# A change to a kernel

A Trainium2 kernel in raw Bass for eight cores. Each change is traced through the code before it is run; then its result is given, and at the end why.

## The inputs

From the reference program:

~~~python
kernel_name = 'mk_seq_postln_d1_jaxref_1024_541b17'
~~~

The reference program's inputs, by name, type and shape, before any split over the cores:

~~~text
L0_attn_x: float32 [8, 2048, 1024]
L0_attn_ln1_g: float32 [1024]
L0_attn_ln1_b: float32 [1024]
L0_attn_Wk: float32 [1024, 1024]
L0_attn_Wv: float32 [1024, 1024]
L0_attn_Wr: float32 [1024, 1024]
L0_attn_Wo: float32 [1024, 1024]
L0_attn_time_decay: float32 [1024]
L0_attn_time_first: float32 [1024]
L0_attn_mix_k: float32 [1024]
L0_attn_mix_v: float32 [1024]
L0_attn_mix_r: float32 [1024]
L0_attn_ln2_g: float32 [1024]
L0_attn_ln2_b: float32 [1024]
L0_attn_Wfk: float32 [1024, 4096]
L0_attn_Wfv: float32 [4096, 1024]
L0_attn_Wfr: float32 [1024, 1024]
L0_ffn_W_experts: float32 [8, 1024, 1024]
L0_ffn_b_experts: float32 [8, 1024]
L0_ffn_W_router: float32 [8, 1024]
L0_ffn_b_router: float32 [8]
~~~

## The kernel

This version passes the check below. Parts that the changes do not touch are left out, as marked.

~~~python
import numpy as np
import concourse.bass as bass
import concourse.mybir as mybir
from concourse.bass_utils import run_bass_kernel_spmd
F32 = mybir.dt.float32
BF16 = mybir.dt.bfloat16
I32 = mybir.dt.int32
U32 = mybir.dt.uint32
ALU = mybir.AluOpType
ACT = mybir.ActivationFunctionType
AX = mybir.AxisListType
D = 1024
NT = 8
L = 2048
C = 512
NC = L // C
NG = L // 128
F = 4096
E = 8
LNEPS = 1e-5
WKVEPS = 1e-8
ACT_SET_LN_EXP = 6
HT = 22
NTILE = 2 * HT
GA = 12
NA = 6
ROWW = 1552
XBO = 1024
XBW = ROWW - XBO
XGR = 6
XTR = 3
YOR = 5
NW = 5 * NC
def build_nc():
    nc = bass.Bass("TRN2", target_bir_lowering=False)
    def din(name, shape):
        return nc.dram_tensor(name, shape, F32, kind="ExternalInput").ap()
    def dint(name, shape, dt):
        return nc.dram_tensor(name, shape, dt, kind="Internal").ap()
    x_h = din("x", [L, D])
    Wk_h = din("Wk", [D, D])
    Wv_h = din("Wv", [D, D])
    Wr_h = din("Wr", [D, D])
    Wo_h = din("Wo", [D, D])
    Wfk_h = din("Wfk", [D, F])
    Wfv_h = din("Wfv", [F, D])
    Wfr_h = din("Wfr", [D, D])
    WexpT_h = din("WexpT", [E, D, D])
    cols_h = din("cols", [128, 9 * NT])
    wrt_h = din("wrt", [128, NT * E])
    bexp_h = din("b_experts", [E, D])
    brouter_h = din("b_router", [1, E])
    out_h = nc.dram_tensor("out", [L, D], F32, kind="ExternalOutput").ap()
    x2_hbm = dint("x2_hbm", [L, D], F32)
    z2_hbm = dint("z2_hbm", [L, D], BF16)
    row_hbm = dint("row_hbm", [L, ROWW], F32)
    xb_hbm = dint("xb_hbm", [L, XBW], F32)
    y_hbm = dint("y_hbm", [L, D], F32)
    wfk_b = dint("wfk_b", [D, F], BF16)
    wfv_b = dint("wfv_b", [F, D], BF16)
    wfr_b = dint("wfr_b", [D, D], BF16)
    wexp_b = dint("wexp_b", [E, D, D], BF16)
    MB = 17536
    CAP = 211808
    A0 = 12288
    cur = [0]
    def size_of(shape, dtype):
        return int(np.prod(shape[1:])) * (2 if dtype == BF16 else 4)
    def const_at(name, shape, dtype):
        off = cur[0]
        cur[0] = (off + size_of(shape, dtype) + 31) & ~31
        assert cur[0] <= A0, (name, cur[0])
        return nc.alloc_sbuf_tensor_at(name, shape, dtype, offset=MB + off)
    def at(name, shape, dtype, off):
        assert A0 + off + size_of(shape, dtype) <= CAP, (name, off)
        return nc.alloc_sbuf_tensor_at(name, shape, dtype, offset=MB + A0 + off)
# ... lines 77 to 84 left out
    ident_f = const_at("ident_f", [128, 128], F32)
    ident_b = const_at("ident_b", [128, 128], BF16)
    tri_b = const_at("tri_b", [128, 128], BF16)
    ones_b = const_at("ones_b", [128, 128], BF16)
# ... lines 89 to 92 left out
    carB = const_at("carB", [128, NT], F32)
    st = [const_at(f"st{i}", [128, 12], F32) for i in range(2)]
    mv = [const_at(f"mv{i}", [128, 2], F32) for i in range(2)]
    ngm = [const_at(f"ngm{i}", [128, 1], F32) for i in range(2)]
    rs = [const_at(f"rs{i}", [128, 2], F32) for i in range(2)]
    st2 = [const_at(f"stb{i}", [128, 12], F32) for i in range(2)]
    mv2 = [const_at(f"mvb{i}", [128, 2], F32) for i in range(2)]
# ... lines 100 to 148 left out
    tok_f = const_at("tok_f", [128, HT], F32)
    tok_u = [const_at(f"tok_u{r}", [128, HT], U32) for r in range(2)]
    g1, b1, g2, b2, mk, mvv, mr, td, tf = [cols[:, i * NT:(i + 1) * NT] for i in range(9)]
    Wk_sb = at("Wk_sb", [128, NT * D], BF16, 0)
# ... lines 153 to 160 left out
    XP = C + 2
# ... lines 162 to 169 left out
    xw = [at(f"xw{i}", [128, D], F32, 186400 + 4096 * i) for i in range(2)]
    z2 = [at(f"z2{i}", [128, D], BF16, 194592 + 2048 * i) for i in range(2)]
    Wfv_s = [at(f"Wfv_s{h}", [128, 32 * C], BF16, 32768 * h) for h in range(2)]
    wring = [at("wr0", [128, NT * D], BF16, 65536), at("wr1", [128, NT * D], BF16, 90112)]
    ym = at("ym", [128, NT * C], BF16, 81920)
    z2in = at("z2in", [128, 4 * D], BF16, 106496)
    yn = at("yn", [128, NT * XP], BF16, 114688)
    rr = [at(f"rr{i}", [128, D], BF16, 122912 + 2048 * i) for i in range(4)]
    kk = [at(f"kk{j}", [128, C], BF16, 131104 + 1024 * j) for j in range(32)]
    RB4 = 4 * ROWW
    x3 = [at(f"x3_{i}", [128, ROWW], F32, 163872 + RB4 * i) for i in range(4)]
    x3b = [t.bitcast(BF16)[:, 2 * XBO + 32:2 * ROWW] for t in x3]
    t1 = [at(f"t1_{i}", [128, C], F32, 188704 + 2048 * i) for i in range(2)]
    rrt = t1 + [at("rrt2", [128, C], F32, 192800)]
    xh = t1
    x3T = at("x3T", [128, D], F32, 194848)
    Wxp = [at(f"Wxp{k}", [128, E * D], BF16, 16384 * k) for k in range(NT)]
    KORD = [4, 5, 6, 0, 1, 2, 3, 7]
    XGO = [131104 + RB4 * i for i in range(4)] + [163872, 163872 + RB4]
    xr_ = [at(f"xrow{i}", [128, ROWW], F32, o) for i, o in enumerate(XGO)]
    xg = [t.bitcast(BF16)[:, 2 * XBO + 32:2 * ROWW] for t in xr_]
    xgT = [at(f"xgT{i}", [128, D], BF16, 131104 + 4 * RB4 + 2048 * i) for i in range(XTR)]
    yo = [at(f"yo{i}", [128, D], F32, o) for i, o in enumerate((188704, 192800, 176288, 180384, 184480))]
    bank = [nc.alloc_psum_tensor(f"bank{i}", [128, 512], F32) for i in range(8)]
    Tb = [bank[i].bitcast(BF16) for i in range(2)]
    Tf = [bank[0], bank[1]]
    KB, VB, RB, WB = bank[2], bank[3], bank[4], [bank[6], bank[7]]
    KKB, RRB, FB = [bank[2], bank[3]], [bank[4], bank[5]], [bank[6], bank[7]]
    YB = [[bank[2 + 2 * i], bank[3 + 2 * i]] for i in range(3)]
    def yb(t):
        return YB[2 * (t % 2)] if t < NA else YB[(1, 0, 2)[(t - NA) % 3]]
    def sem(name):
        return nc.alloc_semaphore(name)
    col_ld, wrt_ld, br_ld, bexp_ld = sem("col_ld"), sem("wrt_ld"), sem("br_ld"), sem("bexp_ld")
    const, cdve, ewc = sem("const"), sem("cdve"), sem("ewc")
    wk_ld = [sem(f"wk_ld{h}") for h in range(2)]
    wv_ld = [sem(f"wv_ld{h}") for h in range(2)]
    wr_ld = [sem(f"wr_ld{h}") for h in range(2)]
    wo_ld = sem("wo_ld")
    wfk_ca = [sem(f"wfk_ca{q}") for q in range(4)]
    wfv_ca = [sem(f"wfv_ca{q}") for q in range(4)]
# ... lines 211 to 221 left out
    wev, bn2, z2s = sem("wev"), sem("bn2"), sem("z2s")
    ring_ld = [sem(f"ring_ld{i}") for i in range(2)]
    wfv_ld = [sem(f"wfv_ld{q}") for q in range(4)]
    z2in_ld = sem("z2in_ld")
    s_ld = [sem(f"s_ld{i}") for i in range(4)]
    xh_ld = [sem(f"xh_ld{i}") for i in range(2)]
    ynz, yms, xas = sem("ynz"), sem("yms"), sem("xas")
    kkmm, relu, sq = sem("kkmm"), sem("relu"), sem("sq")
    rrmm, rre, rrs = sem("rrmm"), sem("rre"), sem("rrs")
    ffmm, ffe, x3a, bn3, x3n, x3c = sem("ffmm"), sem("ffe"), sem("x3a"), sem("bn3"), sem("x3n"), sem("x3c")
    row_st = [sem(f"row_st{i}") for i in range(4)]
    lgm, negs, exs = sem("lgm"), sem("negs"), sem("exs")
    rwds, rwtm, rwts, biasm, biase = (
        sem("rwds"), sem("rwtm"), sem("rwts"), sem("biasm"), sem("biase"))
    cums, ohqs, mtm, mts = sem("cums"), sem("ohqs"), sem("mtm"), sem("mts")
    cntm, sels, selm, idxs = sem("cntm"), sem("sels"), sem("selm"), sem("idxs")
    wx_ld = [sem(f"wx_ld{k}") for k in range(NT)]
    xg_ld = [sem(f"xg_ld{i}") for i in range(XGR)]
    yg_ld = [sem(f"yg_ld{i}") for i in range(XGR)]
    xtp, xte, pmm, yev, bn4, lno = sem("xtp"), sem("xte"), sem("pmm"), sem("yev"), sem("bn4"), sem("lno")
    y_st = [sem(f"y_st{i}") for i in range(YOR)]
    o_st = [sem(f"o_st{i}") for i in range(YOR)]
    def rows_of(h, g):
        return h[g * 128:(g + 1) * 128, :]
    def xtile(g):
        return xr[g - 2] if g in (2, 3) else xl[g % 2]
    def xtile_ld(g):
        return (xl_ld[g], 16) if g < 4 else (xl_ld[g % 2], 16 * (g // 2))
    def xnc(d, o, w):
        return xn[:, d * XP + o: d * XP + o + w]
    def ync(d, o, w):
        return yn[:, d * XP + o: d * XP + o + w]
    def blk(t, d):
        return t[:, d * C:(d + 1) * C]
    def wq(t, kt, o, w):
        return t[:, kt * D + o: kt * D + o + w]
    def halves(t, h):
        return t[:, h * C:(h + 1) * C]
    def u_ff(c, d):
        if c == 0:
            return 32 + d
        return 24 + 16 * c + (d if d < 6 else d + 2)
    def u_rt(g, h):
        c, i = g // 4, g % 4
        if c == NC - 1:
            return 40 + 16 * c + 2 * i + h
        return 40 + 16 * c + (6 if i == 0 else 8 + 2 * i) + h
    FFORD = [[(k // 2, k % 2) for k in range(8)]] * (NC - 1) + [
        [(0, 0), (0, 1), (1, 0), (1, 1), (2, 0), (3, 0), (2, 1), (3, 1)]]
    def ff_k(c, k):
        i, h = FFORD[c][k]
        return 4 * c + i, h
    def stages(c, idx):
        if c == NC - 1:
            return [(idx - o, 4 * c + i) for i, o in enumerate((2, 4, 7, 8)) if 0 <= idx - o <= 5]
        out = []
        for i in range(3, -1, -1):
            pos = idx - 2 * i - 2
            if 0 <= pos <= 6 and pos != 3:
                out.append((pos if pos < 3 else pos - 1, 4 * c + i))
        return out
    def lg_bank(g):
        return FB[0] if g < 12 and g % 4 > 1 else KKB[0]
    def mt_bank(g):
        if g == NG - 1:
            return RRB[1], 256
        return FB[1] if g < 12 and g % 4 else KKB[1], 0
    def attn_t(c, d):
        lo = 2 if c == 0 else 0
        if c + 1 < NC and lo <= d < lo + 4:
            return [(c + 1, 2 * (d - lo)), (c + 1, 2 * (d - lo) + 1)]
        return []
    def attn_mix(c, d):
        if c + 1 == NC:
            return []
        if c == 0:
            return [[], [], [0], [1, 2], [3, 4], [5], [6], [7]][d]
        return [[0], [1], [2], [3], [4], [5], [6, 7], []][d]
# ... lines 300 to 303 left out
    def sq_src(h, off, w, n):
        return bass.AP(h.tensor, off, [[w, 128], [128 * w, NT], [1, n]])
    def sq_dst(t, o, n):
        return bass.AP(t, o, [[NT * D, 128], [D, NT], [1, n]])
    def load_xl(e, g):
        if g > 5:
            e.wait_ge(zs, g - 1)
        elif g > 3:
            e.wait_ge(zs, g - 3)
        e.dma_start(xtile(g)[:], rows_of(x_h, g)).then_inc(xtile_ld(g)[0], 16)
    def load_xr(e, g):
        if g > 1:
            e.wait_ge(wev, 2 * (g - 1))
        else:
            e.wait_ge(zs, 3 + g)
        e.dma_start(xr[g % 2][:], rows_of(x_h, g)).then_inc(xr_ld[g % 2], 16)
    def store_x2(e, g):
        e.wait_ge(wev, 2 * (g + 1))
        e.dma_start(rows_of(x2_hbm, g), xw[g % 2][:]).then_inc(x2_st[g % 2], 16)
    def store_z2(e, g):
        e.wait_ge(z2s, g + 1)
        e.dma_start(rows_of(z2_hbm, g), z2[g % 2][:]).then_inc(z2_st[g % 2], 16)
    def load_wfv(e, q, h):
        e.dma_start(bass.AP(Wfv_s[h], q * 8 * C, [[32 * C, 128], [C, 8], [1, C]]),
                    bass.AP(wfv_b.tensor, q * 8 * 128 * D + h * C, [[D, 128], [128 * D, 8], [1, C]])
                    ).then_inc(wfv_ld[q], 16)
# ... lines 330 to 376 left out
    def load_ring(e, w):
# ... lines 378 to 387 left out
        else:
            e.wait_ge(wfr_ca, 16)
            src = sq_src(wfr_b, 0, D, D)
        e.dma_start(sq_dst(wring[w % 2], 0, D), src).then_inc(ring_ld[w % 2], 16)
    def load_s(e, g):
        if g > 3:
            e.wait_ge(row_st[g % 4], 32 * (g // 4))
        e.wait_ge(x2_st[g % 2], 16 * (g // 2 + 1))
        e.dma_start(x3[g % 4][:, 0:D], rows_of(x2_hbm, g)).then_inc(s_ld[g % 4], 16)
    def load_xh(e, g):
        if g % 4 == 0 and g:
            e.wait_ge(x3a, 2 * g)
        for h in range(2):
            n = 2 * g + h
            if n > 1:
                e.wait_ge(xas, n - 1)
            e.dma_start(xh[h][:], x_h[g * 128:(g + 1) * 128, h * C:(h + 1) * C]).then_inc(xh_ld[h], 16)
    def store_row(e, g):
        e.wait_ge(biase, 2 * (g + 1))
        e.dma_start(rows_of(row_hbm, g), x3[g % 4][:]).then_inc(row_st[g % 4], 16)
        e.dma_start(rows_of(xb_hbm, g), x3[g % 4][:, XBO:ROWW]).then_inc(row_st[g % 4], 16)
    def load_z2in(e, c):
        e.wait_ge(tp, u_ff(c - 1, 7) + 1)
        for i in range(2):
            e.wait_ge(z2_st[i], 16 * 2 * (c + 1))
        e.dma_start(bass.AP(z2in, 0, [[4 * D, 128], [D, 4], [1, D]]),
                    bass.AP(z2_hbm.tensor, c * C * D, [[D, 128], [128 * D, 4], [1, D]])).then_inc(z2in_ld, 16)
# ... lines 415 to 440 left out
                load_plane(e, 7, 0, E // 2)
            if c + 1 < NC:
                store_row(e, 4 * c)
    def load_plane(e, k, lo, hi):
        e.dma_start(bass.AP(Wxp[k], lo * D, [[E * D, 128], [D, hi - lo], [1, D]]),
                    bass.AP(wexp_b.tensor, lo * D * D + k * 128 * D, [[D, 128], [D * D, hi - lo], [1, D]])
                    ).then_inc(wx_ld[k], 16)
    def moe_sync(e):
        e.wait_ge(ffmm, 30)
        for k in range(2):
            load_plane(e, k, 0, E)
        e.wait_ge(ffmm, 32)
        for k in range(2, 4):
            load_plane(e, k, 0, E)
        e.wait_ge(ffe, 32)
        load_plane(e, 7, E // 2, E)
        for g in range(12, 16):
            store_row(e, g)
        for i in range(YOR):
            e.wait_ge(o_st[i], 16 * sum(1 for t in range(HT, NTILE) if t % YOR == i))
    def pe_attn_t(e, c, d):
        n = 8 * c + d
        if d == 0:
            e.wait_ge(zs, 4 * (c + 1))
        if n > 1:
            e.wait_ge(te, n - 1)
        for i in range(4):
            m = e.transpose(Tb[n % 2][:, i * 128:(i + 1) * 128], z[i][:, d * 128:(d + 1) * 128], ident_b[:])
        m.then_inc(tp, 1)
    def pe_ff_t(e, c, d):
        n = u_ff(c, d)
        if d == 0:
            e.wait_ge(z2in_ld, 16 * (c + 1))
        e.wait_ge(te, n - 1)
        for i in range(4):
            m = e.transpose(Tb[n % 2][:, i * 128:(i + 1) * 128], z2in[:, i * D + d * 128: i * D + d * 128 + 128],
                            ident_b[:])
        m.then_inc(tp, 1)
    def pe_group(e, out, lhs, rhs, n, s, ready=None):
        for kt in range(n):
            if ready is not None:
                e.wait_ge(ready, kt + 1)
            m = e.matmul(out, lhs(kt), rhs(kt), start=(kt == 0), stop=(kt == n - 1))
        m.then_inc(s, 1)
    def pe_wo(e, c, d):
        n = 8 * c + d
        i, h = d // 2, d % 2
        if d == 0:
            e.wait_ge(ws, 8 * (c + 1))
            if c == 0:
                e.wait_ge(wo_ld, 16)
        if n > 1:
            e.wait_ge(wev, n - 1)
        pe_group(e, WB[h][:], lambda kt: wr_[c % 2][:, kt * C + i * 128: kt * C + i * 128 + 128],
                 lambda kt: wq(Wo_sb, kt, h * C, C), NT, womm)
    def pe_attention(e):
        for d in range(NT):
            pe_attn_t(e, 0, d)
        for c in range(NC):
            par = c % 2
            for d in range(NT):
# ... lines 502 to 506 left out
                if n:
                    e.wait_ge(eks, n)
                pe_group(e, KB[:], lambda kt: wq(Wk_sb, kt, d * 128, 128), lambda kt: blk(xm_k[par], kt), NT, kmm,
                         mixk if n == 0 else None)
                if c == 0 and d % 4 == 0:
                    e.wait_ge(wv_ld[d // 4], 16)
# ... lines 513 to 588 left out
    def pe_ff(e):
        for c in range(NC):
# ... lines 591 to 621 left out
            for k in range(8):
                n = 8 * c + k
                i, h = k // 2, k % 2
                if n > 1:
                    e.wait_ge(rre, n - 1)
                pe_group(e, RRB[h][:], lambda kt: ync(kt, 1 + i * 128, 128), lambda kt: wq(wring[w % 2], kt, h * C, C),
                         NT, rrmm)
            for k in range(8):
# ... lines 630 to 643 left out
                for s, g in stages(c, k):
                    pe_stage(e, s, g)
                if c == NC - 1 and k == 0:
                    pe_select_a(e)
    def pe_select_a(e):
        e.wait_ge(sels, 1)
        e.wait_ge(mts, GA)
        e.wait_ge(rre, 32)
        e.matmul(RRB[1][:, 48:48 + NA], mtab[:, 0:128], sel_a[:], start=True, stop=True)
        e.matmul(RRB[1][0:1, 56:56 + NA], ecol[:], sel_a[:], start=True, stop=True).then_inc(selm, 1)
    def pe_select_b(e):
        e.wait_ge(sels, 2)
        e.wait_ge(mts, NG)
        e.matmul(RRB[1][:, 64:64 + HT - NA], mtab[:, 0:128], sel_0[:], start=True, stop=True)
        e.matmul(RRB[1][:, 88:88 + HT], mtab[:, 128:256], sel_1[:], start=True, stop=True)
        e.matmul(RRB[1][0:1, 256:256 + HT - NA], ecol[:], sel_0[:], start=True, stop=True)
        e.matmul(RRB[1][0:1, 288:288 + HT], ecol[:], sel_1[:], start=True, stop=True).then_inc(selm, 1)
    def pe_xt(e, t):
        e.wait_ge(xg_ld[t % XGR], 16 * (t // XGR + 1))
        if t > 1:
            e.wait_ge(xte, t - 1)
        for kt in range(NT):
            m = e.transpose(Tb[t % 2][:, kt * 128:(kt + 1) * 128], xg[t % XGR][:, kt * 128:(kt + 1) * 128], ident_b[:])
        m.then_inc(xtp, 1)
    def pe_tile(e, t):
        e.wait_ge(xte, t + 1)
        if t == 0:
            e.wait_ge(negs, NG)
            e.wait_ge(mts, NG - 1)
        elif t == 1:
            e.wait_ge(ffe, 32)
        elif t < NA:
            e.wait_ge(yev, 2 * (t - 1))
        elif t == NA:
            e.wait_ge(biase, 2 * NG)
            e.wait_ge(idxs, 2)
        else:
            e.wait_ge(yev, 2 * (t - 2))
        with e.register() as slot_reg:
            e.reg_load(slot_reg, eoff_i[0:1, t:t + 1])
            start = e.snap(slot_reg, donate=True, min_val=0, max_val=(E - 1) * D)
            kept = []
            for i, kt in enumerate(KORD):
                if t == 0:
                    e.wait_ge(wx_ld[kt], 32 if kt == 7 else 16)
                for h in range(2):
                    m = e.matmul(yb(t)[h][:], xgT[t % XTR][:, kt * 128:(kt + 1) * 128],
                                 Wxp[kt][:, bass.ds(start + h * C, C)], start=(i == 0), stop=(i == NT - 1))
                    addr = int(m.ins.ins[0].regref.split("_")[-1])
                    e.free_register(bass.RegisterHandle("PE_tmp_%d" % addr, mybir.EngineType.PE))
                    if i == 0:
                        kept += [addr - 2] if h == 0 else [addr - 4, addr - 2]
            m.then_inc(pmm, 1)
            for r in kept:
                e.free_register(bass.RegisterHandle("PE_tmp_%d" % r, mybir.EngineType.PE))
    def pe_moe(e):
        for idx in range(8, 14):
            for s, g in stages(NC - 1, idx):
                pe_stage(e, s, g)
            if idx == 9:
# ... lines 704 to 706 left out
                pe_xt(e, 1)
            elif idx == 10:
                pe_tile(e, 0)
            elif idx == 11:
                pe_tile(e, 1)
                pe_select_b(e)
                pe_xt(e, 2)
        for t in range(2, NTILE):
            if t + 1 < NTILE:
                pe_xt(e, t + 1)
            pe_tile(e, t)
    def pe_prog(e):
        e.wait_ge(cdve, 1)
        pe_attention(e)
        e.wait_ge(cdve, 3)
        e.wait_ge(const, NCONST)
        pe_ff(e)
        pe_moe(e)
    def act_ln_small(e, mvt, rst, ngt):
        e.activation(rst[:, 0:1], mvt[:, 1:2], ACT.Ln, bias=lneps[:, 0:1])
        e.drain()
        e.activation(rst[:, 0:1], rst[:, 0:1], ACT.Exp, scale=-0.5)
        e.drain()
        e.activation(rst[:, 1:2], ngt[:, 0:1], ACT.Identity, scale=rst[:, 0:1])
        e.drain()
    def act_z(e, g):
        e.wait_ge(bn1, g + 1)
        act_ln_small(e, mv[g % 2], rs[g % 2], ngm[g % 2])
        if g % 4 == 0 and g:
            e.wait_ge(tp, 8 * (g // 4))
        e.activation(z[g % 4][:], xtile(g)[:], ACT.Identity, scale=rs[g % 2][:, 0:1],
                     bias=rs[g % 2][:, 1:2]).then_inc(zs, 1)
    def act_evac(e, c, d):
        n = 8 * c + d
        e.wait_ge(tp, n + 1)
        if c:
            e.wait_ge(mix, 8 * (c - 1) + d + 1)
            e.copy(xnc(d, 0, 1), xnc(d, C, 1))
            e.drain()
        e.activation(xnc(d, 1, C), Tb[n % 2][:, 0:C], ACT.Identity, scale=g1[:, d:d + 1],
                     bias=b1[:, d:d + 1]).then_inc(te, 1)
    def act_ff_evac(e, c, d):
        n = u_ff(c, d)
# ... lines 750 to 758 left out
        e.activation(ync(d, 1, C), Tb[n % 2][:, 0:C], ACT.Identity, scale=g2[:, d:d + 1],
                     bias=b2[:, d:d + 1]).then_inc(te, 1)
    def act_z2(e, g):
        e.wait_ge(bn2, g + 1)
        act_ln_small(e, mv2[g % 2], rs2[g % 2], ngm2[g % 2])
        if g > 1:
            e.wait_ge(z2_st[g % 2], 16 * (g // 2))
        e.activation(z2[g % 2][:], xw[g % 2][:], ACT.Identity, scale=rs2[g % 2][:, 0:1],
                     bias=rs2[g % 2][:, 1:2]).then_inc(z2s, 1)
    def act_ek(e, n):
        e.wait_ge(kmm, n + 1)
        if n > 1:
            e.wait_ge(scb, n - 1)
        e.activation(ek[n % 2][:], KB[:], ACT.Exp).then_inc(eks, 1)
    def act_lnb(e, n):
        e.wait_ge(scb, n + 1)
        e.copy(carB[:, n % NT: n % NT + 1], Bs[n % 2][:, C - 1:C]).then_inc(carb, 1)
        e.drain()
        e.activation(Bs[n % 2][:], Bs[n % 2][:], ACT.Ln, bias=wkveps[:, 0:1]).then_inc(lnb, 1)
    def act_q(e, n):
        e.wait_ge(rmm, n + 1)
        if n > 1:
            e.wait_ge(ws, n - 1)
        e.activation(qs[n % 2][:], RB[:], ACT.Exp, scale=-1.0).then_inc(qes, 1)
        e.drain()
        e.activation(qs[n % 2][:], qs[n % 2][:], ACT.Ln, bias=1.0).then_inc(l1s, 1)
    def act_rc(e, n):
        e.wait_ge(lsum, n + 1)
        e.activation(qs[n % 2][:], qs[n % 2][:], ACT.Exp, scale=-1.0).then_inc(rcs, 1)
    def act_attention(e):
        for d in range(NT):
# ... lines 790 to 813 left out
    def act_stage(e, s, g):
        if s == 0:
            if g:
                e.wait_ge(lgm, g)
            for h in range(2):
                u = u_rt(g, h)
                e.wait_ge(tp, u + 1)
                e.copy(x3T[:, h * C:(h + 1) * C], Tf[u % 2][:]).then_inc(te, 1)
        elif s == 1:
            e.wait_ge(negs, g + 1)
            e.activation(ex8[:], mx8[:], ACT.Exp, bias=negm[:, 0:1]).then_inc(exs, 1)
    def act_ln3(e, g):
        e.wait_ge(bn3, g + 1)
        act_ln_small(e, mv2[g % 2], rs2[g % 2], ngm2[g % 2])
        e.activation(x3[g % 4][:, 0:D], x3[g % 4][:, 0:D], ACT.Identity, scale=rs2[g % 2][:, 0:1],
                     bias=rs2[g % 2][:, 1:2]).then_inc(x3n, 1)
    def act_ff(e):
        for c in range(NC):
            for j in range(32):
                n = 32 * c + j
                e.wait_ge(kkmm, n + 1)
                if j == 0 and c:
                    e.wait_ge(ffmm, 8 * c)
                e.activation(kk[j][:], KKB[n % 2][:], ACT.Relu, scale=0.5).then_inc(relu, 1)
                if c and j % 4 == 3:
                    for s, g in stages(c - 1, 8 + j // 4):
                        act_stage(e, s, g)
            for s in range(8 + 2):
                e.drain()
                if s < 8:
# ... lines 844 to 846 left out
                    e.wait_ge(rrmm, n + 1)
                    e.activation(rrt[s % 3][:], RRB[s % 2][:], ACT.Exp, scale=-1.0).then_inc(rre, 1)
                if 1 <= s < 9:
                    e.activation(rrt[(s - 1) % 3][:], rrt[(s - 1) % 3][:], ACT.Ln, bias=1.0)
                if s >= 2:
                    k = s - 2
                    e.activation(halves(rr[k // 2], k % 2), rrt[k % 3][:], ACT.Exp, scale=-1.0).then_inc(rrs, 1)
            for k in range(8):
                if k < 4 and c + 1 < NC:
# ... lines 856 to 864 left out
    def act_moe(e):
        def evac(t):
            e.wait_ge(xtp, t + 1)
            if t >= XTR:
                e.wait_ge(pmm, t - XTR + 1)
            e.copy(xgT[t % XTR][:], Tb[t % 2][:]).then_inc(xte, 1)
        evac(0)
        for t in range(NTILE):
            if t + 1 < NTILE:
                evac(t + 1)
            if t > HT + 1:
                act_fin(e, t - 2)
        for t in range(NTILE - 2, NTILE):
            act_fin(e, t)
    def act_fin(e, t):
        k = t - HT
        e.wait_ge(bn4, k + 1)
        act_ln_small(e, mv[k % 2], rs[k % 2], ngm[k % 2])
        e.activation(yo[t % YOR][:], yo[t % YOR][:], ACT.Identity, scale=rs[k % 2][:, 0:1],
                     bias=rs[k % 2][:, 1:2]).then_inc(lno, 1)
    def act_prog(e):
        e.add_instruction(mybir.InstLoadActFuncSet(
            name=e.bass.get_next_instruction_name(), act_func_set_id=ACT_SET_LN_EXP, ins=[], outs=[]))
        e.wait_ge(const, 3)
        for g in range(4):
            act_z(e, g)
        e.wait_ge(const, NCONST)
        e.wait_ge(col_ld, 16)
        e.activation(tdtmp[:], td, ACT.Exp)
        e.drain()
        e.activation(ew_c[:], tdtmp[:], ACT.Exp, scale=-1.0).then_inc(ewc, 1)
        e.activation(etf_c[:], tf, ACT.Exp).then_inc(ewc, 1)
        act_attention(e)
        act_ff(e)
        act_moe(e)
    def dve_stats(e, src, stt, mvt, ngt, s):
        e.bn_stats(stt[:, 0:6], src[:, 0:C])
        e.bn_stats(stt[:, 6:12], src[:, C:D])
        e.drain()
        e.bn_aggr(mvt[:], stt[:])
        e.drain()
        e.tensor_scalar(ngt[:], mvt[:, 0:1], -1.0, None, ALU.mult).then_inc(s, 1)
    def dve_ln1(e, g):
        s, v = xtile_ld(g)
        e.wait_ge(s, v)
        if g > 1:
            e.wait_ge(zs, g - 1)
        dve_stats(e, xtile(g), st[g % 2], mv[g % 2], ngm[g % 2], bn1)
    def mix_one(e, dst, m, c, d, s):
        e.scalar_tensor_tensor(blk(dst[c % 2], d), blk(xm_r[c % 2], d), m[:, d:d + 1], xnc(d, 0, C),
                               ALU.mult, ALU.add).then_inc(s, 1)
    def dve_dx(e, c, d):
        e.wait_ge(te, 8 * c + d + 1)
        if c > 1 and d == 0:
            e.wait_ge(rmm, 8 * (c - 1))
        e.tensor_tensor(blk(xm_r[c % 2], d), xnc(d, 1, C), xnc(d, 0, C), ALU.subtract)
        e.drain()
    def dve_mix(e, c, d):
        dve_dx(e, c, d)
        mix_one(e, xm_k, mk, c, d, mixk)
        mix_one(e, xm_v, mvv, c, d, mixv)
        mix_one(e, xm_r, mr, c, d, mix)
    def dve_scan(e, n):
# ... lines 928 to 940 left out
        else:
            ia, ib = carA[:, d:d + 1], carB[:, d:d + 1]
            e.wait_ge(carb, 8 * (c - 1) + d + 1)
        e.tensor_tensor_scan(Bs[n % 2][:], ew_b, ek[n % 2][:], ib, ALU.mult, ALU.add).then_inc(scb, 1)
        e.tensor_tensor_scan(As[n % 2][:], ew_b, pp[n % 2][:], ia, ALU.mult, ALU.add)
    def dve_lsum(e, n):
        e.wait_ge(lnb, n + 1)
        e.wait_ge(l1s, n + 1)
        e.tensor_tensor(qs[n % 2][:], qs[n % 2][:], Bs[n % 2][:], ALU.add).then_inc(lsum, 1)
    def dve_w(e, n):
        c, d = n // NT, n % NT
        e.wait_ge(rcs, n + 1)
        if c > 1 and d == 0:
            e.wait_ge(womm, 8 * (c - 1))
        e.tensor_copy(carA[:, d:d + 1], As[n % 2][:, C - 1:C])
        e.tensor_tensor(blk(wr_[c % 2], d), As[n % 2][:], qs[n % 2][:], ALU.mult).then_inc(ws, 1)
    def dve_resid(e, c, d):
# ... lines 958 to 960 left out
        if h == 0:
            e.wait_ge(xr_ld[g % 2], 16 * (g // 2 + 1))
            if g > 1:
                e.wait_ge(z2s, g - 1)
                e.wait_ge(x2_st[g % 2], 16 * (g // 2))
        e.tensor_tensor(halves(xw[g % 2], h), WB[h][:], halves(xr[g % 2], h), ALU.add).then_inc(wev, 1)
        e.drain()
        e.bn_stats(st2[g % 2][:, 6 * h:6 * h + 6], halves(xw[g % 2], h))
        if h == 1:
            e.drain()
            e.bn_aggr(mv2[g % 2][:], st2[g % 2][:])
            e.drain()
            e.tensor_scalar(ngm2[g % 2][:], mv2[g % 2][:, 0:1], -1.0, None, ALU.mult).then_inc(bn2, 1)
    def dve_ym(e, c, d):
        n = u_ff(c, d)
        e.wait_ge(te, n + 1)
        if c and d == 0:
            e.wait_ge(kkmm, 32 * c)
        e.tensor_tensor(blk(ym, d), ync(d, 1, C), ync(d, 0, C), ALU.add).then_inc(yms, 1)
    def dve_attention(e):
        for d in range(NT):
# ... lines 982 to 1006 left out
    def dve_stage(e, s, g):
        if s == 1:
# ... lines 1009 to 1016 left out
            e.drain()
            e.tensor_scalar(negm[:], mx8[:, 0:1], -1.0, None, ALU.mult).then_inc(negs, 1)
            e.max_index(ix8[:], mx8[:], lg[:])
            e.drain()
# ... lines 1021 to 1038 left out
            e.drain()
            e.scalar_tensor_tensor(rwd[:], o12[:, 0:8], pw[:, 0:1], rwd[:], ALU.mult, ALU.add).then_inc(rwds, 1)
        elif s == 2:
            oht = oh[g % 2]
# ... lines 1043 to 1046 left out
            e.tensor_copy(rwT_b[g % 3][:], RRB[1][0:8, 128:256]).then_inc(rwts, 1)
            e.tensor_tensor(cum[:], cum[:], oht[:], ALU.add).then_inc(cums, 1)
            e.drain()
            e.tensor_reduce(rank[:], bass.AP(t16, 0, [[16, 128], [8, 2], [1, 8]]), AX.X, ALU.add)
# ... lines 1051 to 1073 left out
        elif s == 3:
# ... lines 1075 to 1079 left out
            bk, o = mt_bank(g)
            e.tensor_tensor(mtab[:], bk[:, o:o + 256], mtab[:], ALU.add).then_inc(mts, 1)
        elif s > 3:
            h = s - 4
            e.wait_ge(biasm, 2 * g + h + 1)
            e.wait_ge(x3c, g + 1)
            e.tensor_tensor(halves(x3[g % 4], h), RRB[0][:, 0:C], halves(x3[g % 4], h), ALU.add).then_inc(biase, 1)
    def by_expert(t, o, n):
        return bass.AP(t, o, [[t.shape[1], 128], [8, n], [1, 8]])
    def eq_by(n):
        return bass.AP(eqm, 0, [[8, 128], [0, n], [1, 8]])
    def dve_index_a(e):
# ... lines 1092 to 1115 left out
        e.drain()
        e.tensor_scalar(sel_a[:], iota_f[:, 0:NA], pos2[:, 0:1], None, ALU.is_equal).then_inc(sels, 1)
    def dve_index_b(e):
        e.drain()
# ... lines 1120 to 1146 left out
        e.tensor_scalar(sel_0[:], iota_f[:, 0:HT - NA], pos2[:, 0:1], None, ALU.is_equal)
        e.tensor_scalar(sel_1[:], iota_f[:, 0:HT], pos2[:, 1:2], None, ALU.is_equal).then_inc(sels, 1)
    def dve_tok(e, r, lo, hi, o):
        e.tensor_scalar(tok_f[:, 0:hi - lo], RRB[1][:, o:o + hi - lo], -1.0, 4096.0, ALU.mult, ALU.add)
        e.drain()
        return e.tensor_copy(tok_u[r][:, lo:hi], tok_f[:, 0:hi - lo])
    def dve_lists_a(e):
        e.wait_ge(selm, 1)
        e.tensor_copy(eoff_i[0:1, 0:NA], RRB[1][0:1, 56:56 + NA])
        dve_tok(e, 0, 0, NA, 48).then_inc(idxs, 1)
    def dve_lists_b(e):
        e.wait_ge(selm, 2)
        e.tensor_copy(eoff_i[0:1, NA:HT], RRB[1][0:1, 256:256 + HT - NA])
        e.tensor_copy(eoff_i[0:1, HT:2 * HT], RRB[1][0:1, 288:288 + HT])
        dve_tok(e, 0, NA, HT, 64)
        e.drain()
        dve_tok(e, 1, 0, HT, 88).then_inc(idxs, 1)
    def dve_ff(e):
        for c in range(NC):
# ... lines 1166 to 1171 left out
            for k in range(8):
# ... lines 1173 to 1177 left out
                if n > 1:
                    e.wait_ge(x3a, n - 1)
                e.tensor_tensor(t1[n % 2][:], FB[n % 2][:], halves(rr[g % 4], h), ALU.mult).then_inc(ffe, 1)
                e.wait_ge(x3a, n + 1)
                e.bn_stats(st2[g % 2][:, 6 * h:6 * h + 6], halves(x3[g % 4], h))
                if h == 1:
                    if g > 1:
                        e.wait_ge(x3n, g - 1)
                    e.drain()
                    e.bn_aggr(mv2[g % 2][:], st2[g % 2][:])
                    e.drain()
                    e.tensor_scalar(ngm2[g % 2][:], mv2[g % 2][:, 0:1], -1.0, None, ALU.mult).then_inc(bn3, 1)
                if c + 1 < NC and k < 4:
                    for d in range(2 * k, 2 * k + 2):
                        dve_ym(e, c + 1, d)
                for s, g in stages(c, k):
                    dve_stage(e, s, g)
                if c == NC - 1 and k == 0:
                    dve_lists_a(e)
    def dve_out(e, t):
        r, k = (0, t) if t < HT else (1, t - HT)
        for h in range(2):
            if h == 0:
                e.wait_ge(pmm, t + 1)
                if t >= HT:
                    e.wait_ge(yg_ld[t % XGR], 16 * sum(1 for q in range(HT, t + 1) if q % XGR == t % XGR))
                if t == 2:
                    e.wait_ge(row_st[2], 32 * 4)
                elif t == 3:
                    e.wait_ge(row_st[3], 32 * 4)
                if t >= YOR:
                    p = t - YOR
                    if p < HT:
                        e.wait_ge(y_st[t % YOR], 16 * (p // YOR + 1))
                    else:
                        e.wait_ge(o_st[t % YOR], 16 * sum(1 for q in range(HT, p + 1) if q % YOR == t % YOR))
            e.scalar_tensor_tensor(halves(yo[t % YOR], h), yb(t)[h][:], xr_[t % XGR][:, D + r:D + r + 1],
                                   halves(xr_[t % XGR], h), ALU.mult, ALU.add).then_inc(yev, 1)
        if r:
            if k > 1:
                e.wait_ge(lno, k - 1)
            e.drain()
            dve_stats(e, yo[t % YOR], st[k % 2], mv[k % 2], ngm[k % 2], bn4)
    def dve_moe(e):
        for idx in range(8, 14):
            for s, g in stages(NC - 1, idx):
                dve_stage(e, s, g)
            if idx == 11:
                dve_out(e, 0)
                dve_lists_b(e)
        for t in range(1, NTILE):
            dve_out(e, t)
    def dve_prog(e):
        e.wait_ge(const, 2)
        e.tensor_scalar(ident_b[:], iota_f[:], iota_p[:, 0:1], None, ALU.is_equal).then_inc(cdve, 1)
        for g in range(4):
            dve_ln1(e, g)
        e.tensor_scalar(ident_f[:], iota_f[:], iota_p[:, 0:1], None, ALU.is_equal).then_inc(cdve, 1)
        e.tensor_scalar(tri_b[:], iota_f[:], iota_p[:, 0:1], None, ALU.is_gt).then_inc(cdve, 1)
        e.wait_ge(const, NCONST)
        e.wait_ge(col_ld, 16)
        e.tensor_copy(ppart[:], iota_p[:])
        e.tensor_scalar(negp[:], iota_p[:], -1.0, None, ALU.mult)
        e.drain()
        e.tensor_single_scalar(eq_i[:], ppart[:], 4, ALU.arith_shift_right)
        e.drain()
        e.tensor_copy(eq_f[:], eq_i[:])
        e.drain()
        e.scalar_tensor_tensor(jq[:], eq_f[:], -16.0, iota_p[:], ALU.mult, ALU.add)
        e.tensor_scalar(eqm[:], iota_f[:, 0:8], eq_f[:, 0:1], None, ALU.is_equal)
        e.tensor_scalar(ecol[:], eq_f[:], float(D), None, ALU.mult)
        dve_attention(e)
        dve_ff(e)
        dve_moe(e)
    NCONST = 10
    def cast_load(e, dst, src, s):
        e.dma_start(dst, src).then_inc(s, 16)
    def pool_casts(e, k):
        if k < 4:
            cast_load(e, bass.AP(wfk_b.tensor, k * D, [[F, D], [1, D]]), bass.AP(Wfk_h.tensor, k * D, [[F, D], [1, D]]),
                      wfk_ca[k])
        elif k == 4:
            cast_load(e, wfr_b, Wfr_h, wfr_ca)
        elif k < 9:
            q = k - 5
            cast_load(e, wfv_b[q * D:(q + 1) * D, :], Wfv_h[q * D:(q + 1) * D, :], wfv_ca[q])
        else:
            ex = k - 9
            cast_load(e, wexp_b[ex], WexpT_h[ex], exp_ca)
    def pool_attention(e):
# ... lines 1268 to 1278 left out
        for i in range(4):
            e.memset(x3[i][:, D:XBO + 16], 0.0)
    def pool_xadd(e, g):
        e.wait_ge(s_ld[g % 4], 16 * (g // 4 + 1))
        for h in range(2):
            e.wait_ge(xh_ld[h], 16 * (g + 1))
            e.tensor_tensor(halves(x3[g % 4], h), xh[h][:], halves(x3[g % 4], h), ALU.add).then_inc(xas, 1)
    def pool_ff(e):
        for c in range(NC):
# ... lines 1288 to 1293 left out
            for k in range(8):
                n = 8 * c + k
                g, h = ff_k(c, k)
                e.wait_ge(ffe, n + 1)
                e.tensor_tensor(halves(x3[g % 4], h), t1[n % 2][:], halves(x3[g % 4], h), ALU.add).then_inc(x3a, 1)
                if n == 31:
                    pool_first(e)
                if h == 1:
                    e.wait_ge(x3n, g + 1)
                    e.tensor_copy(x3b[g % 4], x3[g % 4][:, 0:D]).then_inc(x3c, 1)
    def gather_row(e, t, last):
        e.indirect_dma_start(xr_[t % XGR][:], None, row_hbm[0:last, :],
                             bass.IndirectOffsetOnAxis(tok_u[0][:, t:t + 1], 0),
                             bounds_check=last - 1, oob_is_err=False).then_inc(xg_ld[t % XGR], 16)
    def pool_first(e):
        e.wait_ge(idxs, 1)
        for i in range(4):
            e.wait_ge(row_st[i], 32 * (GA // 4))
        e.wait_ge(ffmm, 32)
        for t in range(2):
            gather_row(e, t, GA * 128)
    def pool_moe(e):
        last_row = e.to_reg(L - 1)
        def gather_x(t):
            e.indirect_dma_start(xr_[t % XGR][:, XBO:ROWW], None, xb_hbm,
                                 bass.IndirectOffsetOnAxis(tok_u[1][:, t - HT:t - HT + 1], 0),
                                 bounds_check=last_row, oob_is_err=False).then_inc(xg_ld[t % XGR], 16)
        def gather_y(t):
            e.indirect_dma_start(xr_[t % XGR][:, 0:D], None, y_hbm,
                                 bass.IndirectOffsetOnAxis(tok_u[1][:, t - HT:t - HT + 1], 0),
                                 bounds_check=last_row, oob_is_err=False).then_inc(yg_ld[t % XGR], 16)
        def scatter(h, s, t):
            r, k = (0, t) if t < HT else (1, t - HT)
            e.indirect_dma_start(h, bass.IndirectOffsetOnAxis(tok_u[r][:, k:k + 1], 0), yo[t % YOR][:], None,
                                 bounds_check=last_row, oob_is_err=False).then_inc(s[t % YOR], 16)
        for t in range(2, NA):
            if t > 3:
                e.wait_ge(row_st[t - 4], 32 * 4)
            gather_row(e, t, GA * 128)
        e.wait_ge(idxs, 2)
        for t in range(HT):
            e.wait_ge(yev, 2 * (t + 1))
            scatter(y_hbm, y_st, t)
            if t == 0:
                for i in range(4):
                    e.wait_ge(row_st[i], 32 * 4)
            if t + XGR < HT:
                gather_row(e, t + XGR, L)
            else:
                gather_x(t + XGR)
        for i in range(YOR):
            e.wait_ge(y_st[i], 16 * sum(1 for q in range(HT) if q % YOR == i))
        for t in range(HT, HT + XGR):
            gather_y(t)
        for t in range(HT, NTILE):
            if t + XGR < NTILE:
                e.wait_ge(yev, 2 * (t + 1))
                gather_x(t + XGR)
                gather_y(t + XGR)
            if t > HT:
                e.wait_ge(lno, t - HT)
                scatter(out_h, o_st, t - 1)
        e.wait_ge(lno, HT)
        scatter(out_h, o_st, NTILE - 1)
    def pool_prog(e):
        e.iota(iota_f[:], [[1, 128]], channel_multiplier=0, allow_small_or_imprecise_dtypes=True).then_inc(const, 1)
        e.iota(iota_p[:], [[1, 1]], channel_multiplier=1, allow_small_or_imprecise_dtypes=True).then_inc(const, 1)
        e.memset(lneps[:], LNEPS).then_inc(const, 1)
        for h in range(2):
            for dst, src, s in [(Wk_sb, Wk_h, wk_ld), (Wv_sb, Wv_h, wv_ld), (Wr_sb, Wr_h, wr_ld)]:
                cast_load(e, sq_dst(dst, h * C, C), sq_src(src, h * C, D, C), s[h])
        cast_load(e, sq_dst(Wo_sb, 0, D), sq_src(Wo_h, 0, D, D), wo_ld)
        cast_load(e, bexp_sb[:], bexp_h, bexp_ld)
        e.memset(wkveps[:], WKVEPS).then_inc(const, 1)
        e.memset(ones_b[:], 1.0).then_inc(const, 1)
        e.memset(ones8[:], 1.0).then_inc(const, 1)
        e.memset(cum[:], 0.0).then_inc(const, 1)
        e.memset(bass.AP(xn, 0, [[NT * XP, 128], [XP, NT], [1, 1]]), 0.0).then_inc(const, 1)
        e.memset(mtab[:], 0.0).then_inc(const, 1)
        e.memset(a16[:], 0.0).then_inc(const, 1)
        pool_attention(e)
        pool_ff(e)
        pool_moe(e)
    with nc.Block() as blkk:
        @blkk.sync
        def _(eng):
            sync_prog(eng)
        @blkk.gpsimd
        def _(eng):
            pool_prog(eng)
        @blkk.tensor
        def _(eng):
            pe_prog(eng)
        @blkk.vector
        def _(eng):
            dve_prog(eng)
        @blkk.scalar
        def _(eng):
            act_prog(eng)
# ... lines 1393 to 1396 left out
    def col(name):
        return np.asarray(inputs[name]).reshape(NT, 128).T
# ... lines 1399 to 1426 left out
~~~

## The check

Each version is built for the chip and then run in the instruction-level simulator with its race detector on. The run must end, and the outputs must be finite and agree with the reference within bounds. A version can fail by a data race, a semaphore race, a deadlock, NaN or inf, wrong values, a read of memory that it has not written, or a refusal by the build. The simulator fills memory that was never written with NaN and refuses most reads of bytes that still belong to an earlier tile.

## Change 1, to the kernel above

~~~diff
--- before.py
+++ after.py
@@ -27,9 +27,9 @@
 ROWW = 1552
 XBO = 1024
 XBW = ROWW - XBO
-XGR = 6
+XGR = 8
 XTR = 3
-YOR = 5
+XBR = 4
 NW = 5 * NC
 def build_nc():
     nc = bass.Bass("TRN2", target_bir_lowering=False)
@@ -55,7 +55,7 @@
     z2_hbm = dint("z2_hbm", [L, D], BF16)
     row_hbm = dint("row_hbm", [L, ROWW], F32)
     xb_hbm = dint("xb_hbm", [L, XBW], F32)
-    y_hbm = dint("y_hbm", [L, D], F32)
+    y_hbm = dint("y_hbm", [L, ROWW], F32)
     wfk_b = dint("wfk_b", [D, F], BF16)
     wfv_b = dint("wfv_b", [F, D], BF16)
     wfr_b = dint("wfr_b", [D, D], BF16)
@@ -185,11 +185,12 @@
     x3T = at("x3T", [128, D], F32, 194848)
     Wxp = [at(f"Wxp{k}", [128, E * D], BF16, 16384 * k) for k in range(NT)]
     KORD = [4, 5, 6, 0, 1, 2, 3, 7]
-    XGO = [131104 + RB4 * i for i in range(4)] + [163872, 163872 + RB4]
+    XGO = [131104 + RB4 * i for i in range(4)] + [163872 + RB4 * i for i in range(4)]
     xr_ = [at(f"xrow{i}", [128, ROWW], F32, o) for i, o in enumerate(XGO)]
     xg = [t.bitcast(BF16)[:, 2 * XBO + 32:2 * ROWW] for t in xr_]
     xgT = [at(f"xgT{i}", [128, D], BF16, 131104 + 4 * RB4 + 2048 * i) for i in range(XTR)]
-    yo = [at(f"yo{i}", [128, D], F32, o) for i, o in enumerate((188704, 192800, 176288, 180384, 184480))]
+    xbuf = [at(f"xbuf{i}", [128, XBW], F32, 188704 + 4 * XBW * i) for i in range(XBR)]
+    xbg = [t.bitcast(BF16)[:, 32:2 * XBW] for t in xbuf]
     bank = [nc.alloc_psum_tensor(f"bank{i}", [128, 512], F32) for i in range(8)]
     Tb = [bank[i].bitcast(BF16) for i in range(2)]
     Tf = [bank[0], bank[1]]
@@ -237,10 +238,10 @@
     cntm, sels, selm, idxs = sem("cntm"), sem("sels"), sem("selm"), sem("idxs")
     wx_ld = [sem(f"wx_ld{k}") for k in range(NT)]
     xg_ld = [sem(f"xg_ld{i}") for i in range(XGR)]
-    yg_ld = [sem(f"yg_ld{i}") for i in range(XGR)]
+    xb_ld = [sem(f"xb_ld{i}") for i in range(XBR)]
     xtp, xte, pmm, yev, bn4, lno = sem("xtp"), sem("xte"), sem("pmm"), sem("yev"), sem("bn4"), sem("lno")
-    y_st = [sem(f"y_st{i}") for i in range(YOR)]
-    o_st = [sem(f"o_st{i}") for i in range(YOR)]
+    y_st = [sem(f"y_st{i}") for i in range(XGR)]
+    o_st = [sem(f"o_st{i}") for i in range(XGR)]
     def rows_of(h, g):
         return h[g * 128:(g + 1) * 128, :]
     def xtile(g):
@@ -456,8 +457,8 @@
         load_plane(e, 7, E // 2, E)
         for g in range(12, 16):
             store_row(e, g)
-        for i in range(YOR):
-            e.wait_ge(o_st[i], 16 * sum(1 for t in range(HT, NTILE) if t % YOR == i))
+        for i in range(XGR):
+            e.wait_ge(o_st[i], 16 * sum(1 for t in range(HT, NTILE) if t % XGR == i))
     def pe_attn_t(e, c, d):
         n = 8 * c + d
         if d == 0:
@@ -659,11 +660,16 @@
         e.matmul(RRB[1][0:1, 256:256 + HT - NA], ecol[:], sel_0[:], start=True, stop=True)
         e.matmul(RRB[1][0:1, 288:288 + HT], ecol[:], sel_1[:], start=True, stop=True).then_inc(selm, 1)
     def pe_xt(e, t):
-        e.wait_ge(xg_ld[t % XGR], 16 * (t // XGR + 1))
+        if HT <= t < HT + XBR:
+            e.wait_ge(xb_ld[t - HT], 16)
+            src = xbg[t - HT]
+        else:
+            e.wait_ge(xg_ld[t % XGR], 16 * (t // XGR + 1))
+            src = xg[t % XGR]
         if t > 1:
             e.wait_ge(xte, t - 1)
         for kt in range(NT):
-            m = e.transpose(Tb[t % 2][:, kt * 128:(kt + 1) * 128], xg[t % XGR][:, kt * 128:(kt + 1) * 128], ident_b[:])
+            m = e.transpose(Tb[t % 2][:, kt * 128:(kt + 1) * 128], src[:, kt * 128:(kt + 1) * 128], ident_b[:])
         m.then_inc(xtp, 1)
     def pe_tile(e, t):
         e.wait_ge(xte, t + 1)
@@ -880,8 +886,8 @@
         k = t - HT
         e.wait_ge(bn4, k + 1)
         act_ln_small(e, mv[k % 2], rs[k % 2], ngm[k % 2])
-        e.activation(yo[t % YOR][:], yo[t % YOR][:], ACT.Identity, scale=rs[k % 2][:, 0:1],
-                     bias=rs[k % 2][:, 1:2]).then_inc(lno, 1)
+        row = xr_[t % XGR][:, 0:D]
+        e.activation(row, row, ACT.Identity, scale=rs[k % 2][:, 0:1], bias=rs[k % 2][:, 1:2]).then_inc(lno, 1)
     def act_prog(e):
         e.add_instruction(mybir.InstLoadActFuncSet(
             name=e.bass.get_next_instruction_name(), act_func_set_id=ACT_SET_LN_EXP, ins=[], outs=[]))
@@ -1199,25 +1205,15 @@
         for h in range(2):
             if h == 0:
                 e.wait_ge(pmm, t + 1)
-                if t >= HT:
-                    e.wait_ge(yg_ld[t % XGR], 16 * sum(1 for q in range(HT, t + 1) if q % XGR == t % XGR))
-                if t == 2:
-                    e.wait_ge(row_st[2], 32 * 4)
-                elif t == 3:
-                    e.wait_ge(row_st[3], 32 * 4)
-                if t >= YOR:
-                    p = t - YOR
-                    if p < HT:
-                        e.wait_ge(y_st[t % YOR], 16 * (p // YOR + 1))
-                    else:
-                        e.wait_ge(o_st[t % YOR], 16 * sum(1 for q in range(HT, p + 1) if q % YOR == t % YOR))
-            e.scalar_tensor_tensor(halves(yo[t % YOR], h), yb(t)[h][:], xr_[t % XGR][:, D + r:D + r + 1],
-                                   halves(xr_[t % XGR], h), ALU.mult, ALU.add).then_inc(yev, 1)
+                e.wait_ge(xg_ld[t % XGR], 16 * (t // XGR + 1))
+            row = halves(xr_[t % XGR], h)
+            e.scalar_tensor_tensor(row, yb(t)[h][:], xr_[t % XGR][:, D + r:D + r + 1], row,
+                                   ALU.mult, ALU.add).then_inc(yev, 1)
         if r:
             if k > 1:
                 e.wait_ge(lno, k - 1)
             e.drain()
-            dve_stats(e, yo[t % YOR], st[k % 2], mv[k % 2], ngm[k % 2], bn4)
+            dve_stats(e, xr_[t % XGR], st[k % 2], mv[k % 2], ngm[k % 2], bn4)
     def dve_moe(e):
         for idx in range(8, 14):
             for s, g in stages(NC - 1, idx):
@@ -1315,46 +1311,52 @@
     def pool_moe(e):
         last_row = e.to_reg(L - 1)
         def gather_x(t):
-            e.indirect_dma_start(xr_[t % XGR][:, XBO:ROWW], None, xb_hbm,
+            e.wait_ge(const, NCONST + XBR)
+            e.indirect_dma_start(xbuf[t - HT][:], None, xb_hbm,
+                                 bass.IndirectOffsetOnAxis(tok_u[1][:, t - HT:t - HT + 1], 0),
+                                 bounds_check=last_row, oob_is_err=False).then_inc(xb_ld[t - HT], 16)
+        def gather_y(t):
+            e.indirect_dma_start(xr_[t % XGR][:], None, y_hbm,
                                  bass.IndirectOffsetOnAxis(tok_u[1][:, t - HT:t - HT + 1], 0),
                                  bounds_check=last_row, oob_is_err=False).then_inc(xg_ld[t % XGR], 16)
-        def gather_y(t):
-            e.indirect_dma_start(xr_[t % XGR][:, 0:D], None, y_hbm,
-                                 bass.IndirectOffsetOnAxis(tok_u[1][:, t - HT:t - HT + 1], 0),
-                                 bounds_check=last_row, oob_is_err=False).then_inc(yg_ld[t % XGR], 16)
-        def scatter(h, s, t):
-            r, k = (0, t) if t < HT else (1, t - HT)
-            e.indirect_dma_start(h, bass.IndirectOffsetOnAxis(tok_u[r][:, k:k + 1], 0), yo[t % YOR][:], None,
-                                 bounds_check=last_row, oob_is_err=False).then_inc(s[t % YOR], 16)
+        def stored(t):
+            if t < HT:
+                e.wait_ge(y_st[t % XGR], 16 * (t // XGR + 1))
+            else:
+                e.wait_ge(o_st[t % XGR], 16 * sum(1 for q in range(HT, t + 1) if q % XGR == t % XGR))
         for t in range(2, NA):
             if t > 3:
                 e.wait_ge(row_st[t - 4], 32 * 4)
             gather_row(e, t, GA * 128)
         e.wait_ge(idxs, 2)
+        for i in range(XBR):
+            e.memset(xbuf[i][:], 0.0).then_inc(const, 1)
         for t in range(HT):
             e.wait_ge(yev, 2 * (t + 1))
-            scatter(y_hbm, y_st, t)
+            e.indirect_dma_start(y_hbm, bass.IndirectOffsetOnAxis(tok_u[0][:, t:t + 1], 0), xr_[t % XGR][:], None,
+                                 bounds_check=last_row, oob_is_err=False).then_inc(y_st[t % XGR], 16)
             if t == 0:
                 for i in range(4):
                     e.wait_ge(row_st[i], 32 * 4)
-            if t + XGR < HT:
-                gather_row(e, t + XGR, L)
-            else:
-                gather_x(t + XGR)
-        for i in range(YOR):
-            e.wait_ge(y_st[i], 16 * sum(1 for q in range(HT) if q % YOR == i))
-        for t in range(HT, HT + XGR):
+            if t + 6 < HT:
+                if t > 1:
+                    stored(t - 2)
+                gather_row(e, t + 6, L)
+            elif t + 6 < HT + XBR:
+                gather_x(t + 6)
+        for i in range(XGR):
+            e.wait_ge(y_st[i], 16 * sum(1 for q in range(HT) if q % XGR == i))
+        for t in range(HT, HT + 5):
             gather_y(t)
-        for t in range(HT, NTILE):
-            if t + XGR < NTILE:
-                e.wait_ge(yev, 2 * (t + 1))
-                gather_x(t + XGR)
-                gather_y(t + XGR)
+        for t in range(HT, NTILE + 1):
             if t > HT:
                 e.wait_ge(lno, t - HT)
-                scatter(out_h, o_st, t - 1)
-        e.wait_ge(lno, HT)
-        scatter(out_h, o_st, NTILE - 1)
+                e.indirect_dma_start(out_h, bass.IndirectOffsetOnAxis(tok_u[1][:, t - 1 - HT:t - HT], 0),
+                                     xr_[(t - 1) % XGR][:, 0:D], None,
+                                     bounds_check=last_row, oob_is_err=False).then_inc(o_st[(t - 1) % XGR], 16)
+            if t + 5 < NTILE:
+                stored(t - 3)
+                gather_y(t + 5)
     def pool_prog(e):
         e.iota(iota_f[:], [[1, 128]], channel_multiplier=0, allow_small_or_imprecise_dtypes=True).then_inc(const, 1)
         e.iota(iota_p[:], [[1, 1]], channel_multiplier=1, allow_small_or_imprecise_dtypes=True).then_inc(const, 1)
~~~

### Trace

1. Hunks in order.
 - Constants: `XGR` goes 6 to 8, `YOR` goes, `XBR = 4` comes.
 - `y_hbm` widens to `[L, ROWW]`.
 - `XGO` gets eight row slots, the last four at 163872 + 6208·i. `yo` is replaced by `xbuf`/`xbg` at 188704 + 2112·i.
 - Semaphores: `yg_ld` goes, `xb_ld[4]` comes, `y_st` and `o_st` become eight each.
 - The sync tail waits on eight `o_st`.
 - `pe_xt` picks `xbg` for tiles 22 to 25.
 - `act_fin` normalises `xr_` in place.
 - `dve_out` loses its store waits and writes `xr_` in place.
 - `pool_moe` is rewritten: memsets of `xbuf`, full-row scatter to `y_hbm`, full-row `gather_y`, and `stored()`.

2. Space. `RB4` is 4·1552 = 6208. Slots 0 to 3 run 131104 to 155936; `xgT` runs to 162080; slots 4 to 7 run 163872 to 188704, exactly `x3[0..3]`. `xbuf` runs 188704 to 197152. The limit is `CAP` − `A0` = 199520, so there are 2368 bytes left and no operand shares bytes with `xgT`. The asserts hold.

3. Who used the `xbuf` bytes before? `t1` (188704 to 192800), `rrt2` (to 194848) and `x3T` (194848 to 198944). The memsets stand after `e.wait_ge(idxs, 2)`. The second `idxs` needs `selm` 2, which comes from `pe_select_b` after `e.wait_ge(mts, NG)`. Group 15 has offset 8 in `stages`, so its stage 3 falls at idx 11, after its stage 0 and 1 work on `x3T`. `pe_stage` is left out, but the `lgm`, `negs` and `mts` chain in the printed stages puts the logits before `mts`. `t1` was last read by Pool in the `x3a` add; Pool then waited `x3n` 16, which stands behind `x3a` 32. `rrt` was read by ScalarE into `rr`, which the `ffe` products use; the DVE wait for it is in left-out lines. No live reader is found.

4. Slots 6 and 7 are `x3[2]` and `x3[3]`. Is a row store still reading them? `gather_row(e, 6, L)` is issued at t = 0, after the loop `e.wait_ge(row_st[i], 32 * 4)` over all four. Tile 7 follows at t = 1. The stores themselves stood behind `biase`, the last write to `x3`. The removed `row_st[2]`/`row_st[3]` waits in `dve_out` protected `yo` bytes that no longer exist. Slots 4 and 5 keep `row_st[t - 4]`.

5. Slot reuse, first pass. At t the loop does `stored(t - 2)` and gathers t + 6; (t + 6) % 8 = (t − 2) % 8.
 - t = 2: `y_st[0]` ≥ 16, gather 8 into slot 0.
 - t = 10: `y_st[0]` ≥ 32, gather 16.
 - t = 15: `stored(13)`, `y_st[5]` ≥ 32, gather 21 into slot 5.
 The scatter of t − 2 was behind `yev`, hence behind `pmm` and the transposes, so the slot's PE, DVE and DMA readers are all finished.

6. `xg_ld` counts. Each t from 0 to 43 has exactly one increment of 16: `gather_row` below 22, `gather_y` from 22. Slot 6: tiles 6, 14, 22, 30, 38 give 16 to 80, matching `16 * (t // XGR + 1)`. PE skips the wait for 22 to 25, yet `dve_out` waits each of them, so no two gathers on one semaphore are in flight unobserved.

7. Second pass on Pool. After every `y_st` total is met, gathers 22 to 26 go to slots 6, 7, 0, 1, 2, whose occupants 14 to 18 are stored.
 - t = 22: no scatter, `stored(19)` (`y_st[3]` ≥ 48; tiles 3, 11, 19), gather 27 into slot 3.
 - t = 25: scatter 24 after `lno` ≥ 3, `stored(22)` gives `o_st[6]` ≥ 16, gather 30 into slot 6.
 - t = 38: `stored(35)`, `o_st[3]` counts 27 and 35, so 32; gather 43.
 - t = 44: `lno` ≥ 22, scatter 43.
 All `stored()` waits name increments already issued.

8. Could this be a cycle? At Pool trip t, `lno` ≥ t − 22 needs `act_fin(t - 1)`, which stands after `evac(t + 2)` in ScalarE's program. That needs `pe_xt(t + 2)`, hence gather t + 2. By then Pool has issued gathers up to t + 4, so it is available. At the phase border, `pe_xt(22)` stands before `pe_tile(21)` and needs `xb_ld[0]`. `gather_x(22)` is issued at t = 16, before `yev` of 21 is asked for. `pe_xt(25)` precedes tile 24 and needs the gather issued at t = 19. `pe_xt(26)` needs `gather_y(26)`, which needs `yev` 44, that is tile 21: earlier in PE order. The chain drains.

9. Contents of `y_hbm` rows. The first-pass scatter sends `xr_[t % XGR][:]`, all 1552 columns: the sum in 0 to 1023, weights at 1024 on, bf16 x from 1040. Second pass `xr_[:, D + 1]` and `xg` thus come back with the gather. For tiles 22 to 25 the x comes from `xb_hbm`; `xbg` is bf16 32 to 1056, 1024 wide, the same layout as `xb_hbm` rows stored from `x3[:, XBO:ROWW]`. The skipped weight column is read from `xr_`, loaded by `gather_y`.

10. Padding rows. Empty list slots give token 4096, out of bounds, and the DMA leaves the row alone. Is stale content NaN? `xbuf` is zeroed first, with `e.wait_ge(const, NCONST + XBR)` before the gathers. `const` holds 10 from the printed increments and gets 4 more, all from Pool. Slots 4 to 7 hold `x3` rows, written in full: the memset covers D to 1040, `x3b` the rest. Slots 0 to 3 hold `kk` values, finite bf16 pairs. In-place sums on a never-filled row repeat at most a few times and stay finite; they are never scattered.

11. In-place arithmetic. `scalar_tensor_tensor` has one PSUM input and one SBUF tensor whose bytes equal the output exactly; the scalar column 1024 + r lies outside both halves. `dve_stats` follows a `drain`, and ScalarE waits `bn4` before rewriting. The output scatter waits `lno`. The source `xr_[:, 0:D]` is a row-strided SBUF slice starting at dim 0, legal for a DMA as the Trainium skill describes.

12. DRAM order. Two DMAs from one queue are not ordered, the Trainium skill says, so `gather_y` needs the semaphores: the loop over `y_st[i]` totals (slots 0 to 5: 48, slots 6 and 7: 32) covers all 22 scatters. `gather_x` stands after the `row_st` waits at t = 0. Sync's `o_st` sums cover all 22 final scatters.

13. Weighing. Every removed wait has its object gone or a replacement. The riskiest new access is the reuse of a row slot that is now also a scatter source; `stored(t - 2)` and `stored(t - 3)` close it. Second is the `xbuf` memset over `x3T`, closed by `idxs` 2. No fault was found; the remaining doubt lies in left-out lines and in how padding rows behave. The forecast is a pass.

Verdict before the run: it passes the check (chance of passing: 86 in 100).

### Result

The version passed the check. It also gave the right result on a Trainium2 chip.

## Why change 1 passed

A near version failed with a data race:

~~~text
RaceCondition: Single-core race (core 0)
WRITE(xbuf0_238) without proper synchronization with prior op WRITE(xbuf0_238) which is Pool instruction #131, but this WRITE is only synchronized with Pool instructions through #126. The current op is SDMA packets on SWDGE queue 0 (qPoolDynamic) engines 0,1,2,3,4,5,6,7,8,9,10,11,12,13,14,15 (#64 on engine 0).
Prior Instruction I-908 :  PL Memset out=[dt.float32@xbuf0_238_set:[[528, 128], [1, 528]]] mode=Const constant=0 
[cut]
~~~

From that version to this one:

~~~diff
--- before.py
+++ after.py
@@ -1312,4 +1312,5 @@
         last_row = e.to_reg(L - 1)
         def gather_x(t):
+            e.wait_ge(const, NCONST + XBR)
             e.indirect_dma_start(xbuf[t - HT][:], None, xb_hbm,
                                  bass.IndirectOffsetOnAxis(tok_u[1][:, t - HT:t - HT + 1], 0),
@@ -1330,5 +1331,5 @@
         e.wait_ge(idxs, 2)
         for i in range(XBR):
-            e.memset(xbuf[i][:], 0.0)
+            e.memset(xbuf[i][:], 0.0).then_inc(const, 1)
         for t in range(HT):
             e.wait_ge(yev, 2 * (t + 1))
~~~

The easiest place to break is the hand-over of `xbuf` from a Pool memset to a Pool-issued DMA. `e.memset(xbuf[i][:], 0.0).then_inc(const, 1)` and `gather_x` stand on the same queue, but the gather's bytes are written by the SDMA engines, and program order does not make the memset complete first. In the near version the memset had no increment and `gather_x` no wait. Its message names the pair: the SWDGE write of `xbuf0_238` against Pool instruction #131, the `Memset` I-908, with the DMA synchronised only with Pool instructions through #126. The later `yev` waits did not cover it, since nothing in them follows from the memset.

This version gives each of the four memsets a count and makes `gather_x` run `e.wait_ge(const, NCONST + XBR)`, that is 14. Ten increments of `const` are printed in `pool_prog`, so 14 is reached only when all four memsets are complete. The rule used is the message's own: a DMA write needs proper synchronization with the prior engine write, here by a semaphore wait.

The other risk, reuse of a row slot that is also a scatter source, is held by `stored(t - 2)` and `stored(t - 3)`, and the DRAM turn-round by the loop over `y_st[i]`, which also frees the slots that tiles 22 to 26 take.

The trace in hindsight. The forecast was right. Step 10 carried the deciding line, quoting `e.wait_ge(const, NCONST + XBR)` and counting 10 plus 4, and put the zeroing before the gathers, but only as a guard against stale NaN; it did not name the two writes as a race. Step 13 weighed the memset only against `x3T` and left out the hazard the near version met.

Step 4 is false in "The removed `row_st[2]`/`row_st[3]` waits in `dve_out` protected `yo` bytes that no longer exist": the old `yo` 2 to 4, at 176288 to 188576, lay inside `x3[2]` and `x3[3]`, and those bytes are now row slots 6 and 7. The `row_st` loop at t = 0 protects them.

Step 2 is false in "no operand shares bytes with `xgT`": `kk[24]` to `kk[30]` lie over 155936 to 162080, and the wait for `ffmm` 32 in `pool_first`, ahead of the first gather, keeps them apart. Step 3's list of earlier users of the `xbuf` bytes omits `xw` and `z2`, whose stores `load_s` and `load_z2in` wait for.

Step 3 leaned on left-out lines of `pe_stage` and `dve_ff`; step 10's finite stale rows were partly assumed. The run settles both for the simulator, and the chip run gave the right result.

To carry over. When a Pool memset prepares a buffer that a later Pool-issued DMA writes, check for an increment on the memset or on a later Pool compute instruction and a wait that covers it before the DMA, or an explicit drain; standing on one queue does not order them.
